# A change to a kernel

A Trainium2 kernel in Tile. Each change is traced through the code before it is run; then its result is given, and at the end why.

## The inputs

The reference program's inputs, by name, type and shape:

~~~text
L0_attn_hidden_states: float32 [8, 256, 256]
L0_attn_Wq: float32 [2048, 256]
L0_attn_Wk: float32 [2048, 256]
L0_attn_Wv: float32 [2048, 256]
L0_attn_Wg: float32 [2048, 256]
L0_attn_Wo: float32 [256, 2048]
L0_attn_Ws1: float32 [16, 256]
L0_attn_Ws2: float32 [1024, 16]
L0_attn_bs2: float32 [1024]
L0_attn_g_norm_weight: float32 [128]
L0_ffn_gate_W_packed: int32 [2048, 128]
L0_ffn_gate_scales: float32 [2048, 8]
L0_ffn_up_W_packed: int32 [2048, 128]
L0_ffn_up_scales: float32 [2048, 8]
L0_ffn_down_W_packed: int32 [256, 1024]
L0_ffn_down_scales: float32 [256, 64]
~~~

## The kernel

This version passes the check below. Lines that stand in the diff are not repeated here, as marked.

~~~python
from contextlib import ExitStack
import numpy as np
import concourse.bass as bass
import concourse.tile as tile
from concourse import mybir
from concourse._compat import with_exitstack
from concourse.masks import make_identity, make_upper_triangular
F32 = mybir.dt.float32
I32 = mybir.dt.int32
AF = mybir.ActivationFunctionType
ALU = mybir.AluOpType
AX = mybir.AxisListType
PSUM = bass.MemoryType.PSUM
P = 128
B, T, D = 8, 256, 256
H, DK, M = 16, 128, 64
MLP = 2048
NQ = MLP // 32 // 8
NTOK = B * T
G = 512
NG = NTOK // G
TC = G // P
EPS = 1e-5
CLAMP = 32.0
# ... lines 25 to 30 stand in the diff
    const = ctx.enter_context(tc.tile_pool(name="const", bufs=1))
# ... lines 32 to 42 stand in the diff
    mask = const.tile([P, 3 * P], F32, tag="mask", name="mask")
    tri, ones = mask[:, 0:P], mask[:, P : 2 * P]
    nhalf = const.tile([P, TC], F32, tag="nhalf", name="nhalf")
    bm2 = const.tile([P, 1], F32, tag="bm2", name="bm2")
    bm6 = const.tile([P, 1], F32, tag="bm6", name="bm6")
    cos = const.tile([P, T], F32, tag="cos", name="cos")
    sin = const.tile([P, T], F32, tag="sin", name="sin")
    w_s1 = const.tile([P, 2, 64], F32, tag="w_s1", name="w_s1")
    w_s2 = const.tile([64, H * M], F32, tag="w_s2", name="w_s2")
    one_at = const.tile([64, 1], F32, tag="one_at", name="one_at")
    gw = const.tile([P, 1], F32, tag="gw", name="gw")
    w_o = const.tile([P, H, D], F32, tag="w_o", name="w_o")
    w_gate = const.tile([P, 2, MLP], F32, tag="w_gate", name="w_gate")
    w_up = const.tile([P, 2, MLP], F32, tag="w_up", name="w_up")
# ... lines 57 to 62 stand in the diff
            out=res[:, g * TC : (g + 1) * TC, :],
# ... lines 64 to 72 stand in the diff
    for r in (0, 32):
# ... lines 74 to 83 stand in the diff
    make_upper_triangular(nc, mask[:, 2 * P : 3 * P])
    nc.gpsimd.memset(nhalf, -0.5)
# ... lines 86 to 91 stand in the diff
        rstd = ln.tile([P, TC], F32, tag="rstd", name="rstd")
        for i in range(TC):
            nc.vector.bn_stats(st[:, i, :], res[:, g * TC + i, :])
# ... lines 95 to 100 stand in the diff
                nc.vector.tensor_scalar(
                    xn[:, i, :], res[:, g * TC + h + i, :], mv[:, h + i, 0:1],
                    rstd[:, h + i : h + i + 1], ALU.subtract, ALU.mult,
                )
            yield
            ps = bank()
            for c in range(2):
                for i in range(2):
                    nc.tensor.transpose(
                        ps[:, (2 * c + i) * P : (2 * c + i + 1) * P], xn[:, i, c::2], ident
# ... lines 111 to 194 stand in the diff
                for i in (0, 2):
                    ffn_down(g, q, i)
# ... lines 197 to 202 stand in the diff
        for h in range(0, H, 4):
            nc.sync.dma_start(out=w_o[:, h : h + 4, :], in_=a["wo"][:, h : h + 4, :])
            nc.gpsimd.tensor_scalar(
                w_o[:, h : h + 4, :], w_o[:, h : h + 4, :], gw, 0.5, ALU.mult, ALU.mult
            )
    def low_rank(g):
        rT = p1.tile([64, G], F32, tag="rT", name="rT")
        ps = bank()
        for c in range(2):
            nc.tensor.matmul(
                ps[0:64, :], lhsT=w_s1[:, c, :], rhs=xT[:, c, g * G : (g + 1) * G],
                start=c == 0, stop=c == 1,
# ... lines 215 to 241 stand in the diff
            nc.tensor.matmul(ps[:, ts], lhsT=rT[0:17, ts], rhs=w_s2[0:17, ms], start=True, stop=True)
# ... lines 243 to 311 stand in the diff
                )
                nc.tensor.matmul(
                    ok[:, 2 * b + 1, mj], lhsT=at[:, P : 2 * P], rhs=es[:, 2 * b, mj],
                    start=True, stop=False,
                )
                nc.tensor.matmul(
# ... lines 318 to 486 stand in the diff
        np.arange(0, DK, 2, dtype=np.float32) / np.float32(DK)
    )
    ang = (pos[None, :] * inv[:, None].astype(np.float32)).astype(np.float32)
    c, s = np.cos(ang).astype(np.float32), np.sin(ang).astype(np.float32)
    return np.concatenate([c, c]), np.concatenate([-s, s])
def _layout(x):
    c = np.ascontiguousarray
    half = MLP // 2
    def pairs(ws):
        w = np.stack([w.T.reshape(P, 2, H // 2, 2 * DK) for w in ws])
        return c(w.transpose(3, 1, 0, 2, 4))
    def packed_in(w):
        return c(w.reshape(half, 2, -1).transpose(2, 1, 0).reshape(-1, MLP))
    cos, sin = _tables()
    n = {k: np.asarray(v) for k, v in x.items()}
    at, ff = "L0_attn_", "L0_ffn_"
    return {
        "x": c(n[at + "hidden_states"].reshape(NTOK, D)),
        "wqkvg": pairs([n[at + w] for w in ("Wq", "Wk", "Wv", "Wg")]),
        "wo": c(n[at + "Wo"].T.reshape(H, DK, D).transpose(1, 0, 2)),
        "ws1": c(np.pad(n[at + "Ws1"].T.reshape(P, 2, 1, 16), [(0, 0)] * 3 + [(0, 16)]).repeat(2, 2).reshape(P, 128)),
        "one_at": (np.arange(64) % 32 == 16).astype(np.float32).reshape(64, 1),
        "ws2": c(n[at + "Ws2"].T),
        "bs2": c(n[at + "bs2"].reshape(1, H * M)),
        "gw": c(n[at + "g_norm_weight"].reshape(DK, 1)),
        "gate": packed_in(n[ff + "gate_W_packed"]),
        "gate_s": packed_in(n[ff + "gate_scales"]),
        "up": packed_in(n[ff + "up_W_packed"]),
        "up_s": packed_in(n[ff + "up_scales"]),
        "down": c(n[ff + "down_W_packed"].T.reshape(8, P, D).transpose(1, 0, 2).reshape(P, MLP)),
        "down_s": c(n[ff + "down_scales"].T.reshape(8, NQ, D).transpose(1, 0, 2).reshape(NQ, MLP)),
        "cos": c(cos),
        "sin": c(sin),
    }
def kernel(**inputs):
    import concourse.bacc as bacc
    from concourse.bass_utils import run_bass_kernel_spmd
    nc = bacc.Bacc("TRN2", target_bir_lowering=False, num_devices=1)
    arrays, aps = {}, {}
    for name, v in _layout(inputs).items():
        key = f"in_{name}_dram"
        arrays[key] = v
        aps[name] = nc.dram_tensor(key, v.shape, mybir.dt.from_np(v.dtype), kind="ExternalInput").ap()
    out = nc.dram_tensor("out_0_dram", (NTOK, D), F32, kind="ExternalOutput").ap()
    with tile.TileContext(nc) as tc:
        layer_kernel(tc, aps, out)
    r = run_bass_kernel_spmd(nc, [arrays], core_ids=[0])
    return r.results[0]["out_0_dram"].reshape(B, T, D)
~~~

## The check

Each version is built for the chip and then run in the instruction-level simulator with its race detector on. The run must end, and the outputs must be finite and agree with the reference within bounds. A version can fail by a data race, a semaphore race, a deadlock, NaN or inf, wrong values, a read of memory that it has not written, or a refusal by the build. The simulator fills memory that was never written with NaN and refuses most reads of bytes that still belong to an earlier tile. Tile gives a tile its slot at its first write; tiles of one tag take their slots in the order in which the code first writes them, while other ready work may be reordered; a deadlock over slots is found when the kernel is built.

## Change 1, to the kernel above

~~~diff
--- before.py
+++ after.py
@@ -25,6 +25,23 @@
 SCALE = DK ** -0.5
 GELU_C = 0.7978845608028654
 GELU_A = 0.044715
+POS = {
+    "scores": (0.0, 0.04),
+    "turn": 0.07,
+    "softmax": 0.15,
+    "weights": (0.19, 0.22),
+    "low": 0.2,
+    "states": 0.3,
+    "outputs": (0.3, 0.36),
+    "back": (0.55, 0.6),
+    "close": (0.1, 0.25),
+    "rope": (0.4, 0.5, 0.6, 0.7),
+    "sums": 0.55,
+    "vg": (0.12, 0.33, 0.45, 0.65),
+}
+NORMS = {1: 1, 3: 2, 5: 3}
+LAST = [1.8, 2.0]
+DUE = [3, 6, 6, 7, 8, 9, 10, 11, 12, 12, 13, 14, 15, 16, 17, 18, 18, 19, 20, 21, 22, 23, 24]
 @with_exitstack
 def layer_kernel(ctx: ExitStack, tc: tile.TileContext, a: dict, out: bass.AP):
     nc = tc.nc
@@ -32,11 +49,35 @@
     ps_p = ctx.enter_context(tc.tile_pool(name="ps", bufs=8, space=PSUM))
     ln = ctx.enter_context(tc.tile_pool(name="ln", bufs=1))
     ff = ctx.enter_context(tc.tile_pool(name="ff", bufs=2))
-    aw = ctx.enter_context(tc.tile_pool(name="aw", bufs=2))
+    de = ctx.enter_context(tc.tile_pool(name="de", bufs=1))
+    aw = ctx.enter_context(tc.tile_pool(name="aw", bufs=1))
     p1 = ctx.enter_context(tc.tile_pool(name="p1", bufs=1))
     p2 = ctx.enter_context(tc.tile_pool(name="p2", bufs=2))
+    chains = []
+    held = {}
+    def need(*gens):
+        while any(c in chains for c in gens):
+            tick()
+    def tick():
+        for c in list(chains):
+            if next(c, chains) is chains:
+                chains.remove(c)
+    def new(pool, shape, tag, bufs=1, dtype=F32):
+        users = held.setdefault(tag, [])
+        if len(users) >= bufs:
+            need(*users[-bufs])
+        t = pool.tile(shape, dtype, tag=tag, name=tag, bufs=bufs)
+        users.append([])
+        at_tag[id(t)] = t, users[-1]
+        return t
+    at_tag = {}
+    def chain(gen, *tiles):
+        chains.append(gen)
+        for t in tiles:
+            at_tag[id(t)][1].append(gen)
+        return gen
     def bank():
-        return ps_p.tile([P, 512], F32, tag="ps", name="ps")
+        return new(ps_p, [P, 512], "ps", 8)
     res = const.tile([P, NTOK // P, D], F32, tag="res", name="res")
     xT = const.tile([P, 2, NTOK], F32, tag="xT", name="xT")
     ident = const.tile([P, P], F32, tag="ident", name="ident")
@@ -57,6 +98,7 @@
     w_down = const.tile([P, 2, MLP], F32, tag="w_down", name="w_down")
     w_dn = w_down.rearrange("p n (c d) -> p (n c) d", d=D)
     steps = [(g, hp) for g in range(NG) for hp in range(H // 2)]
+    N = len(steps)
     wts = {}
     def load_x(g):
         nc.sync.dma_start(
@@ -64,9 +106,10 @@
             in_=a["x"][g * G : (g + 1) * G, :].rearrange("(i p) d -> p i d", p=P),
         )
     def load_w(n, k):
-        w = aw.tile([P, 2, 2, 2 * DK], F32, tag=f"wts{k}", name=f"wts{k}")
-        nc.sync.dma_start(out=w, in_=a["wqkvg"][steps[n][1]][:, k : k + 2])
-        wts[n, k] = w
+        if n < N:
+            w = aw.tile([P, 2, 2, 2 * DK], F32, tag=f"wts{k}", name=f"wts{k}")
+            nc.sync.dma_start(out=w, in_=a["wqkvg"][steps[n][1]][:, k : k + 2])
+            wts[n, k] = w
     load_x(0)
     nc.sync.dma_start(out=w_s1.rearrange("p c f -> p (c f)"), in_=a["ws1"])
     nc.sync.dma_start(out=one_at, in_=a["one_at"])
@@ -74,10 +117,9 @@
         nc.sync.dma_start(out=w_s2[r : r + 16, :], in_=a["ws2"])
         nc.sync.dma_start(out=w_s2[r + 16 : r + 17, :], in_=a["bs2"])
     load_w(0, 0)
-    load_w(0, 2)
     nc.sync.dma_start(out=cos, in_=a["cos"])
     nc.sync.dma_start(out=sin, in_=a["sin"])
-    load_w(1, 0)
+    load_w(0, 2)
     make_identity(nc, ident)
     nc.gpsimd.memset(ones, 1.0)
     make_upper_triangular(nc, mask[:, 0:P])
@@ -86,6 +128,7 @@
     nc.gpsimd.memset(bm2, -2.0)
     nc.gpsimd.memset(bm6, -6.0)
     ctx.enter_context(tc.manual_schedule())
+    normed = {}
     def norm(g):
         st = ln.tile([P, TC, 6], F32, tag="st", name="st")
         mv = ln.tile([P, TC, 2], F32, tag="mv", name="mv")
@@ -95,6 +138,7 @@
             nc.vector.bn_aggr(mv[:, i, :], st[:, i, :])
         nc.vector.tensor_scalar(rstd, mv[:, :, 1], EPS, None, ALU.add)
         nc.gpsimd.tensor_tensor(rstd, rstd, nhalf, ALU.pow)
+        yield
         for h in (0, 2):
             xn = ln.tile([P, 2, D], F32, tag="xn", name="xn")
             for i in range(2):
@@ -111,84 +155,119 @@
                     )
             t = g * G + h * P
             nc.scalar.copy(xT[:, :, t : t + 2 * P], ps.rearrange("p (c t) -> p c t", c=2))
+            yield
     LD, CH = 512, 256
-    def decode():
-        for name, w in (("gate", w_gate), ("up", w_up), ("down", w_down)):
-            for l in range(0, MLP, LD):
-                pks = ff.tile([P, LD], I32, tag="f", name="pk", bufs=8)
-                scs = ff.tile([P, LD], F32, tag="f", name="sc", bufs=8)
-                nc.sync.dma_start(out=pks, in_=a[name][:, l : l + LD])
-                for r in range(8):
-                    nc.sync.dma_start(
-                        out=scs[16 * r : 16 * r + 16, :],
-                        in_=a[name + "_s"][r : r + 1, l : l + LD].to_broadcast([16, LD]),
-                    )
-                for o in range(0, LD, CH):
-                    part(pks[:, o : o + CH], scs[:, o : o + CH], w[:, :, l + o : l + o + CH])
-                    yield
-    def part(pk, sc, w):
-        u = ff.tile([P, 2, CH], I32, tag="f", name="u", bufs=8)
-        sg = ff.tile([P, 2, CH], I32, tag="f", name="sg", bufs=8)
-        nc.vector.tensor_scalar(u[:, 0, :], pk, 7, None, ALU.bitwise_and)
-        nc.vector.tensor_scalar(u[:, 1, :], pk, 4, 7, ALU.logical_shift_right, ALU.bitwise_and)
-        nc.vector.tensor_scalar(sg[:, 0, :], pk, 8, 28, ALU.bitwise_and, ALU.logical_shift_left)
-        nc.vector.tensor_scalar(sg[:, 1, :], pk, 128, 24, ALU.bitwise_and, ALU.logical_shift_left)
-        ra = ff.tile([P, 2, CH], F32, tag="f", name="ra", bufs=8)
-        rb = ff.tile([P, 2, CH], F32, tag="f", name="rb", bufs=8)
-        nc.scalar.activation(ra, u, AF.Relu, bias=bm2, scale=0.5)
-        nc.scalar.activation(rb, u, AF.Relu, bias=bm6)
-        nc.gpsimd.tensor_tensor(ra, ra, rb, ALU.add)
-        nc.vector.scalar_tensor_tensor(rb, u, 0.5, ra, ALU.mult, ALU.add)
-        nc.gpsimd.tensor_tensor(rb, rb, sc.unsqueeze(1).to_broadcast([P, 2, CH]), ALU.mult)
-        nc.vector.tensor_tensor(w.bitcast(I32), rb.bitcast(I32), sg, ALU.bitwise_xor)
+    packed = {}
+    parts = []
+    def load_packed(m):
+        if m < 12:
+            q, name = m // 3, ("gate", "up", "down")[m % 3]
+            pk = new(de, [P, LD], "pk", 2, I32)
+            sc = new(de, [P, LD], "sc", 2)
+            nc.sync.dma_start(out=pk, in_=a[name][:, q * LD : (q + 1) * LD])
+            for r in range(8):
+                nc.sync.dma_start(
+                    out=sc[16 * r : 16 * r + 16, :],
+                    in_=a[name + "_s"][r : r + 1, q * LD : (q + 1) * LD].to_broadcast([16, LD]),
+                )
+            packed[m] = pk, sc
+    def decode_next():
+        m, o = len(parts) // 2, len(parts) % 2 * CH
+        if o == 0:
+            load_packed(m + 1)
+        q, w = m // 3, (w_gate, w_up, w_down)[m % 3]
+        pks, scs = packed[m]
+        pk, sc = pks[:, o : o + CH], scs[:, o : o + CH]
+        w = w[:, :, q * LD + o : q * LD + o + CH]
+        u, sg = (new(de, [P, 2, CH], k, 1, I32) for k in ("u", "sg"))
+        ra, rb = (new(de, [P, 2, CH], k, 1) for k in ("ra", "rb"))
+        def work():
+            nc.vector.tensor_scalar(u[:, 0, :], pk, 7, None, ALU.bitwise_and)
+            nc.vector.tensor_scalar(u[:, 1, :], pk, 4, 7, ALU.logical_shift_right, ALU.bitwise_and)
+            yield
+            nc.scalar.activation(ra, u, AF.Relu, bias=bm2, scale=0.5)
+            nc.scalar.activation(rb, u, AF.Relu, bias=bm6)
+            yield
+            nc.vector.tensor_scalar(sg[:, 0, :], pk, 8, 28, ALU.bitwise_and, ALU.logical_shift_left)
+            nc.vector.tensor_scalar(sg[:, 1, :], pk, 128, 24, ALU.bitwise_and, ALU.logical_shift_left)
+            nc.gpsimd.tensor_tensor(ra, ra, rb, ALU.add)
+            yield
+            nc.vector.scalar_tensor_tensor(rb, u, 0.5, ra, ALU.mult, ALU.add)
+            yield
+            nc.gpsimd.tensor_tensor(rb, rb, sc.unsqueeze(1).to_broadcast([P, 2, CH]), ALU.mult)
+            yield
+            yield
+            nc.vector.tensor_tensor(w.bitcast(I32), rb.bitcast(I32), sg, ALU.bitwise_xor)
+        parts.append(chain(work(), pks, scs, u, sg, ra, rb))
     inter = {}
-    left = [MLP // P // 4 + H // 2 // 2] * NG
-    def added(g, i):
-        done[g, i] = done.get((g, i), 0) + 1
-        if done[g, i] == left[g]:
-            t = g * TC + i
+    done = {}
+    left = 4 + H // 2 // 2
+    def added(t):
+        done[t] = done.get(t, 0) + 1
+        if done[t] == left:
             nc.sync.dma_start(
                 out=out[t * P : (t + 2) * P, :].rearrange("(i p) d -> p i d", p=P),
                 in_=res[:, t : t + 2, :],
             )
-    done = {}
+    def add_to(t, ps):
+        r = res[:, t : t + 2, :]
+        nc.vector.tensor_tensor(r, ps, r, ALU.add)
+        added(t)
+        yield
     def ffn_block(g, n):
         gs = slice(g * G, (g + 1) * G)
         ns = slice(n * P, (n + 1) * P)
-        pg = bank()
+        if g == 0 and n % 4 == 0:
+            while len(parts) < 6 * (n // 4 + 1):
+                decode_next()
+                tick()
+            need(*parts)
+        pg = pgt = bank()
         for c in range(2):
             nc.tensor.matmul(
                 pg, lhsT=w_gate[:, c, ns], rhs=xT[:, c, gs], start=c == 0, stop=c == 1
             )
-        t = ff.tile([P, G], F32, tag="f", name="t", bufs=8)
-        nc.scalar.activation(t, pg, AF.Square)
-        nc.gpsimd.tensor_scalar(t, t, GELU_A, 1.0, ALU.mult, ALU.add)
-        nc.vector.tensor_tensor(t, pg, t, ALU.mult)
+        t = new(ff, [P, G], "t", 2)
+        def gated():
+            nc.scalar.activation(t, pg, AF.Square)
+            yield
+            nc.gpsimd.tensor_scalar(t, t, GELU_A, 1.0, ALU.mult, ALU.add)
+            yield
+            nc.vector.tensor_tensor(t, pg, t, ALU.mult)
+            yield
+            nc.scalar.activation(t, t, AF.Tanh, scale=GELU_C)
+            yield
+            nc.vector.scalar_tensor_tensor(t, t, 1.0, pg, ALU.add, ALU.mult)
+        first = chain(gated(), pgt, t)
         yield
         pu = bank()
         for c in range(2):
             nc.tensor.matmul(
                 pu, lhsT=w_up[:, c, ns], rhs=xT[:, c, gs], start=c == 0, stop=c == 1
             )
-        nc.scalar.activation(t, t, AF.Tanh, scale=GELU_C)
-        nc.vector.scalar_tensor_tensor(t, t, 1.0, pg, ALU.add, ALU.mult)
-        it = ff.tile([P, G], F32, tag="f", name="inter", bufs=8)
-        nc.vector.scalar_tensor_tensor(it, t, 0.5, pu, ALU.mult, ALU.mult)
-        inter[g, n] = it
+        it = new(ff, [P, G], "inter", 5)
+        def both():
+            while first in chains:
+                yield
+            nc.vector.scalar_tensor_tensor(it, t, 0.5, pu, ALU.mult, ALU.mult)
+            yield
+        inter[g, n] = it, chain(both(), t, it, pu)
     def ffn_down(g, q, i):
-        ps = bank().rearrange("p (i d) -> p i d", i=2)
+        need(*(inter[g, n][1] for n in range(4 * q, 4 * q + 4)))
+        pst = bank()
+        ps = pst.rearrange("p (i d) -> p i d", i=2)
         for k in range(2):
             for n in range(4 * q, 4 * q + 4):
                 nc.tensor.matmul(
-                    ps[:, k, :], lhsT=inter[g, n][:, (i + k) * P : (i + k + 1) * P],
+                    ps[:, k, :], lhsT=inter[g, n][0][:, (i + k) * P : (i + k + 1) * P],
                     rhs=w_dn[:, n, :], start=n % 4 == 0, stop=n % 4 == 3,
                 )
-        r = res[:, g * TC + i : g * TC + i + 2, :]
-        nc.vector.tensor_tensor(r, ps, r, ALU.add)
-        added(g, i)
+        chain(add_to(g * TC + i, ps), pst)
     def ffn():
-        for g in range(NG):
-            for q in range(4):
+        for q in range(4):
+            for g in range(NG):
+                for _ in normed.pop(g, ()):
+                    pass
                 for n in range(4 * q, 4 * q + 4):
                     yield from ffn_block(g, n)
                     yield
@@ -197,6 +276,7 @@
                     yield
     cos_b = cos.unsqueeze(1).to_broadcast([P, 2, T])
     sin_b = sin.unsqueeze(1).to_broadcast([P, 2, T])
+    of = {n: {} for n in range(N)}
     rTs = {}
     def load_wo():
         nc.sync.dma_start(out=gw, in_=a["gw"])
@@ -215,27 +295,12 @@
             )
         nc.scalar.activation(rT, ps[0:64, :], AF.Identity, bias=one_at)
         rTs[g] = rT
-    def rope(w, gs, tag):
-        ps = bank()
-        for c in range(2):
-            nc.tensor.matmul(ps, lhsT=w[:, c, :], rhs=xT[:, c, gs], start=c == 0, stop=c == 1)
-        y = p2.tile([P, 2, T], F32, tag=tag, name=tag)
-        z = p2.tile([P, 2, T], F32, tag="z", name="z")
-        pv = ps.rearrange("p (b t) -> p b t", b=2)
-        nc.scalar.copy(z[0:64], pv[64:128])
-        nc.scalar.copy(z[64:128], pv[0:64])
-        nc.vector.tensor_tensor(y, pv, cos_b, ALU.mult)
-        nc.gpsimd.tensor_tensor(z, z, sin_b, ALU.mult)
-        nc.gpsimd.tensor_tensor(y, y, z, ALU.add)
-        return y
-    def project_qk(n):
+    def states(n):
         g, hp = steps[n]
-        gs = slice(g * G, (g + 1) * G)
         ms = slice(hp * P, (hp + 1) * P)
-        w, rT, to = wts[n, 0], rTs[g], of[n]
-        es = to["es"] = p2.tile([P, TC, P], F32, tag="es", name="es")
-        esT = to["esT"] = p2.tile([P, G], F32, tag="esT", name="esT", bufs=3)
-        enz = to["enz"] = p2.tile([P, TC, P], F32, tag="enz", name="enz")
+        rT, to = rTs[g], of[n]
+        es = to["es"] = new(p1, [P, TC, P], "es")
+        esT = to["esT"] = new(p2, [P, G], "esT", 2)
         ps, psT = bank(), bank()
         for i in range(TC):
             ts = slice(i * P, (i + 1) * P)
@@ -243,69 +308,108 @@
             nc.tensor.matmul(
                 psT[:, ts], lhsT=w_s2[32:49, ms], rhs=rT[32:49, ts], start=True, stop=True
             )
-        for t, q in ((es.rearrange("p i m -> p (i m)"), ps), (esT, psT)):
-            nc.vector.tensor_scalar(t, q, CLAMP, -CLAMP, ALU.min, ALU.max)
-            nc.scalar.activation(t, t, AF.Exp)
+        def work():
+            both = ((es.rearrange("p i m -> p (i m)"), ps), (esT, psT))
+            for t, q in both:
+                nc.vector.tensor_scalar(t, q, CLAMP, -CLAMP, ALU.min, ALU.max)
+            yield
+            for t, q in both:
+                nc.scalar.activation(t, t, AF.Exp)
+        to["states"] = chain(work(), ps, psT, es, esT)
+    def sums(n):
+        to = of[n]
+        need(to["states"])
+        es = to["es"]
+        enz = to["enz"] = new(p1, [P, TC, P], "enz")
+        pst = bank()
+        ps = pst.rearrange("p (i m) -> p i m", m=P)
+        nc.tensor.matmul(ps[:, 0::2, :], lhsT=tri, rhs=es[:, 0::2, :], start=True, stop=True)
+        nc.tensor.matmul(ps[:, 1::2, :], lhsT=ones, rhs=es[:, 0::2, :], start=True, stop=False)
+        nc.tensor.matmul(ps[:, 1::2, :], lhsT=tri, rhs=es[:, 1::2, :], start=False, stop=True)
+        def work():
+            for i in range(TC):
+                nc.vector.reciprocal(enz[:, i, :], ps[:, i, :])
+                yield
+        to["sums"] = chain(work(), pst, enz)
+    def rope(n, j, which):
+        g, hp = steps[n]
+        w = wts[n, 0][:, which, :, j * DK : (j + 1) * DK]
+        ps = bank()
+        for c in range(2):
+            nc.tensor.matmul(
+                ps, lhsT=w[:, c, :], rhs=xT[:, c, g * G : (g + 1) * G], start=c == 0, stop=c == 1
+            )
+        tag = "qk"[which]
+        y = new(p2, [P, 2, T], tag, 2)
+        z = new(p2, [P, 2, T], "z", 2)
+        pv = ps.rearrange("p (b t) -> p b t", b=2)
+        def work():
+            nc.scalar.copy(z[0:64], pv[64:128])
+            nc.scalar.copy(z[64:128], pv[0:64])
+            nc.vector.tensor_tensor(y, pv, cos_b, ALU.mult)
+            yield
+            nc.gpsimd.tensor_tensor(z, z, sin_b, ALU.mult)
+            nc.gpsimd.tensor_tensor(y, y, z, ALU.add)
+        of[n][tag, j] = y, chain(work(), ps, y, z)
+    def value(n, i):
+        to = of[n]
+        if i == 0:
+            to["v"] = new(p2, [P, TC, 2 * DK], "v", 2)
+        v, (pst, ps) = to["v"], vg(n, 0, i)
+        def work():
+            nc.scalar.copy(v[:, i : i + 2, :], ps)
+            yield
+        to["v", i] = chain(work(), pst, v)
+    def gate(n, i):
+        to = of[n]
+        if i == 0:
+            to["sg"] = new(p2, [P, TC, 2 * DK], "sgate", 2)
+        s, (pst, ps) = to["sg"][:, i : i + 2, :], vg(n, 1, i)
+        def work():
+            nc.scalar.activation(s, ps, AF.Tanh, scale=0.5)
+            yield
+            nc.vector.scalar_tensor_tensor(s, s, 1.0, ps, ALU.add, ALU.mult)
+        to["sg", i] = chain(work(), pst, to["sg"])
+    def vg(n, which, i):
+        g, w = steps[n][0], wts[n, 2]
+        pst = bank()
+        ps = pst.rearrange("p (i d) -> p i d", i=2)
+        for k in range(2):
+            tt = slice(g * G + (i + k) * P, g * G + (i + k + 1) * P)
+            for c in range(2):
+                nc.tensor.matmul(
+                    ps[:, k, :], lhsT=xT[:, c, tt], rhs=w[:, which, c, :],
+                    start=c == 0, stop=c == 1,
+                )
+        return pst, ps
+    def masked(ts, pss):
+        for t, ps in zip(ts, pss):
+            nc.vector.tensor_tensor(t, ps[:, 0 : 3 * P], mask, ALU.mult)
         yield
-        to["q"], to["k"] = [], []
-        for j in range(2):
-            js = slice(j * DK, (j + 1) * DK)
-            to["q"].append(rope(w[:, 0, :, js], gs, "q"))
-            yield
-            to["k"].append(rope(w[:, 1, :, js], gs, "k"))
-            yield
-            if j == 0:
-                ps = bank().rearrange("p (i m) -> p i m", m=P)
-                nc.tensor.matmul(ps[:, 0::2, :], lhsT=tri, rhs=es[:, 0::2, :], start=True, stop=True)
-                nc.tensor.matmul(ps[:, 1::2, :], lhsT=ones, rhs=es[:, 0::2, :], start=True, stop=False)
-                nc.tensor.matmul(ps[:, 1::2, :], lhsT=tri, rhs=es[:, 1::2, :], start=False, stop=True)
-                for i in range(TC):
-                    nc.vector.reciprocal(enz[:, i, :], ps[:, i, :])
-                yield
-    def project_vg(n):
-        g, hp = steps[n]
-        w, to = wts[n, 2], of[n]
-        v = to["v"] = p2.tile([P, TC, 2 * DK], F32, tag="v", name="v")
-        sg = to["sg"] = p2.tile([P, TC, 2 * DK], F32, tag="sgate", name="sgate")
-        for which in (0, 1):
-            for i in range(0, TC, 2):
-                ps = bank().rearrange("p (i d) -> p i d", i=2)
-                for k in range(2):
-                    tt = slice(g * G + (i + k) * P, g * G + (i + k + 1) * P)
-                    for c in range(2):
-                        nc.tensor.matmul(
-                            ps[:, k, :], lhsT=xT[:, c, tt], rhs=w[:, which, c, :],
-                            start=c == 0, stop=c == 1,
-                        )
-                if which == 0:
-                    nc.scalar.copy(v[:, i : i + 2, :], ps)
-                else:
-                    s = sg[:, i : i + 2, :]
-                    nc.scalar.activation(s, ps, AF.Tanh, scale=0.5)
-                    nc.vector.scalar_tensor_tensor(s, s, 1.0, ps, ALU.add, ALU.mult)
-                yield
-    def scores(n):
-        q, k = of[n]["q"], of[n]["k"]
-        ats = of[n]["at"] = {}
+    def scores(n, j):
+        (q, qc), (k, kc) = of[n]["q", j], of[n]["k", j]
+        need(qc, kc)
+        pss, ats = [], []
+        for b in range(2):
+            ps = bank()
+            nc.tensor.matmul(
+                ps[:, 0:T], lhsT=k[:, b, 0:P], rhs=q[:, b, :], start=True, stop=True
+            )
+            nc.tensor.matmul(
+                ps[:, T : T + P], lhsT=k[:, b, P:T], rhs=q[:, b, P:T], start=True, stop=True
+            )
+            pss.append(ps)
+            ats.append(new(p2, [P, 3 * P], "at", 5))
+        of[n]["at", j] = ats, chain(masked(ats, pss), *ats, *pss)
+    def softmax(n):
+        to = of[n]
+        need(to["at", 0][1], to["at", 1][1], to["sums"])
+        es, enz = to["es"], to["enz"]
+        okt = bank()
+        ok = okt.rearrange("p (i m) -> p i m", m=P)
         for j in range(2):
             for b in range(2):
-                ps = bank()
-                nc.tensor.matmul(
-                    ps[:, 0:T], lhsT=k[j][:, b, 0:P], rhs=q[j][:, b, :], start=True, stop=True
-                )
-                nc.tensor.matmul(
-                    ps[:, T : T + P], lhsT=k[j][:, b, P:T], rhs=q[j][:, b, P:T],
-                    start=True, stop=True,
-                )
-                at = p2.tile([P, 3 * P], F32, tag="at", name="at", bufs=5)
-                nc.vector.tensor_tensor(at, ps[:, 0 : 3 * P], mask, ALU.mult)
-                ats[j, b] = at
-    def softmax(n):
-        ats, es, enz = of[n]["at"], of[n]["es"], of[n]["enz"]
-        ok = bank().rearrange("p (i m) -> p i m", m=P)
-        for j in range(2):
-            for b in range(2):
-                at, mj = ats[j, b], slice(j * M, (j + 1) * M)
+                at, mj = to["at", j][0][b], slice(j * M, (j + 1) * M)
                 nc.tensor.matmul(
                     ok[:, 2 * b, mj], lhsT=at[:, 0:P], rhs=es[:, 2 * b, mj],
                     start=True, stop=True,
@@ -318,169 +422,194 @@
                     ok[:, 2 * b + 1, mj], lhsT=at[:, 2 * P : 3 * P], rhs=es[:, 2 * b + 1, mj],
                     start=False, stop=True,
                 )
-        pr = of[n]["pr"] = p1.tile([P, TC * 2, M], F32, tag="pr", name="pr")
+        pr = to["pr"] = new(p1, [P, TC * 2, M], "pr")
         prf = pr.rearrange("p k m -> p (k m)")
         enzf = enz.rearrange("p i m -> p (i m)")
-        mx = p2.tile([P, TC * 2], F32, tag="mx", name="mx")
-        sm = p2.tile([P, TC * 2], F32, tag="smx", name="smx")
-        nc.vector.tensor_tensor(prf, ok.rearrange("p i m -> p (i m)"), enzf, ALU.mult)
-        nc.vector.tensor_reduce(mx, pr, AX.X, ALU.max)
-        nc.gpsimd.tensor_tensor(
-            pr, pr, mx.unsqueeze(2).to_broadcast([P, TC * 2, M]), ALU.subtract
-        )
-        nc.scalar.activation(prf, prf, AF.Exp, scale=SCALE)
-        nc.vector.tensor_reduce(sm, pr, AX.X, ALU.add)
-        nc.vector.reciprocal(sm, sm)
-        nc.gpsimd.tensor_tensor(prf, prf, enzf, ALU.mult)
-        nc.vector.tensor_tensor(
-            pr, pr, sm.unsqueeze(2).to_broadcast([P, TC * 2, M]), ALU.mult
-        )
+        mx = new(p2, [P, TC * 2], "mx", 2)
+        sm = new(p2, [P, TC * 2], "smx", 2)
+        eps = to["eps"] = new(p2, [P, TC * 2], "eps", 2)
+        def work():
+            nc.vector.tensor_tensor(prf, ok.rearrange("p i m -> p (i m)"), enzf, ALU.mult)
+            nc.vector.tensor_reduce(mx, pr, AX.X, ALU.max)
+            yield
+            nc.gpsimd.tensor_tensor(
+                pr, pr, mx.unsqueeze(2).to_broadcast([P, TC * 2, M]), ALU.subtract
+            )
+            yield
+            nc.scalar.activation(prf, prf, AF.Exp, scale=SCALE)
+            yield
+            nc.vector.tensor_reduce(sm, pr, AX.X, ALU.add)
+            nc.vector.scalar_tensor_tensor(eps, sm, EPS, sm, ALU.mult, ALU.mult)
+            yield
+            nc.gpsimd.tensor_tensor(prf, prf, enzf, ALU.mult)
+        to["softmax"] = chain(work(), okt, enz, pr, mx, sm, eps)
     def turn(n):
-        prf = of[n]["pr"].rearrange("p k m -> p (k m)")
+        to = of[n]
+        need(to["softmax"])
+        prf = to["pr"].rearrange("p k m -> p (k m)")
         ps = bank()
         for i in range(TC):
             nc.tensor.transpose(ps[:, i * P : (i + 1) * P], prf[:, i * P : (i + 1) * P], ident)
-        prT = of[n]["prT"] = p1.tile([P, G], F32, tag="prT", name="prT")
-        nc.scalar.copy(prT, ps)
-    def weights(n):
-        prT, esT = of[n]["prT"], of[n]["esT"]
-        wt = of[n]["wt"] = {}
+        prT = to["prT"] = new(p1, [P, G], "prT")
+        def work():
+            nc.scalar.copy(prT, ps)
+            yield
+        to["turn"] = chain(work(), ps, prT, to["pr"])
+    def weights(n, b):
+        to = of[n]
+        need(to["turn"])
+        prT, esT = to["prT"], to["esT"]
+        pss, wt = [bank(), bank()], []
+        t0 = b * T
+        for j in range(2):
+            wt.append(new(p2, [P, 3 * P], "at", 5))
+        for j in range(2):
+            mj = slice(j * M, (j + 1) * M)
+            nc.tensor.matmul(
+                pss[j][:, 0:T], lhsT=esT[mj, t0 : t0 + P], rhs=prT[mj, t0 : t0 + T],
+                start=True, stop=True,
+            )
+            nc.tensor.matmul(
+                pss[j][:, T : T + P], lhsT=esT[mj, t0 + P : t0 + T], rhs=prT[mj, t0 + P : t0 + T],
+                start=True, stop=True,
+            )
+        to["wt", b] = wt, chain(masked(wt, pss), *wt, *pss)
+    def outputs(n, j):
+        to = of[n]
+        need(to["wt", 0][1], to["wt", 1][1], *(to[k, i] for k in ("v", "sg") for i in (0, 2)))
+        v, sg, eps = to["v"], to["sg"], to["eps"]
+        pot = bank()
+        po = pot.rearrange("p (i d) -> p i d", d=DK)
         for b in range(2):
-            for j in range(2):
-                mj, t0 = slice(j * M, (j + 1) * M), b * T
-                ps = bank()
-                nc.tensor.matmul(
-                    ps[:, 0:T], lhsT=esT[mj, t0 : t0 + P], rhs=prT[mj, t0 : t0 + T],
-                    start=True, stop=True,
-                )
-                nc.tensor.matmul(
-                    ps[:, T : T + P], lhsT=esT[mj, t0 + P : t0 + T], rhs=prT[mj, t0 + P : t0 + T],
-                    start=True, stop=True,
-                )
-                wt[j, b] = p2.tile([P, 3 * P], F32, tag="at", name="wt", bufs=5)
-                nc.vector.tensor_tensor(wt[j, b], ps[:, 0 : 3 * P], mask, ALU.mult)
-    def outputs(n):
-        wt, v, sg = of[n]["wt"], of[n]["v"], of[n]["sg"]
-        ogs = of[n]["og"] = []
-        for j in range(2):
-            po = bank().rearrange("p (i d) -> p i d", d=DK)
-            for b in range(2):
-                w = wt[j, b]
-                v0 = v[:, 2 * b, j * DK : (j + 1) * DK]
-                v1 = v[:, 2 * b + 1, j * DK : (j + 1) * DK]
-                nc.tensor.matmul(po[:, 2 * b, :], lhsT=w[:, 0:P], rhs=v0, start=True, stop=True)
-                nc.tensor.matmul(
-                    po[:, 2 * b + 1, :], lhsT=w[:, P : 2 * P], rhs=v0, start=True, stop=False
-                )
-                nc.tensor.matmul(
-                    po[:, 2 * b + 1, :], lhsT=w[:, 2 * P : 3 * P], rhs=v1, start=False, stop=True
-                )
-            ss = p2.tile([P, TC], F32, tag="ss", name="ss")
-            og = p2.tile([P, TC, DK], F32, tag="og", name="og")
+            w = to["wt", b][0][j]
+            v0 = v[:, 2 * b, j * DK : (j + 1) * DK]
+            v1 = v[:, 2 * b + 1, j * DK : (j + 1) * DK]
+            nc.tensor.matmul(po[:, 2 * b, :], lhsT=w[:, 0:P], rhs=v0, start=True, stop=True)
+            nc.tensor.matmul(
+                po[:, 2 * b + 1, :], lhsT=w[:, P : 2 * P], rhs=v0, start=True, stop=False
+            )
+            nc.tensor.matmul(
+                po[:, 2 * b + 1, :], lhsT=w[:, 2 * P : 3 * P], rhs=v1, start=False, stop=True
+            )
+        ss = new(p2, [P, TC], "ss", 2)
+        og = new(p2, [P, TC, DK], "og", 2)
+        def work():
             for i in range(TC):
                 nc.scalar.activation(
                     og[:, i, :], po[:, i, :], AF.Square, accum_out=ss[:, i : i + 1]
                 )
-            nc.vector.tensor_scalar(ss, ss, 1.0 / DK, EPS, ALU.mult, ALU.add)
+            yield
+            nc.vector.scalar_tensor_tensor(ss, ss, 1.0 / DK, eps[:, j::2], ALU.mult, ALU.add)
             nc.gpsimd.tensor_tensor(ss, ss, nhalf, ALU.pow)
+            yield
+            yield
             for i in range(TC):
                 nc.vector.scalar_tensor_tensor(
                     og[:, i, :], po[:, i, :], ss[:, i : i + 1],
                     sg[:, i, j * DK : (j + 1) * DK], ALU.mult, ALU.mult,
                 )
-            ogs.append(og)
-    def turn_back(n):
-        ogT = of[n]["ogT"] = []
-        for j in range(2):
-            ps = bank()
-            for i in range(TC):
-                nc.tensor.transpose(ps[:, i * P : (i + 1) * P], of[n]["og"][j][:, i, :], ident)
-            to = p2.tile([P, G], F32, tag="ogT", name="ogT", bufs=4)
-            nc.scalar.copy(to, ps)
-            ogT.append(to)
-    def close(n):
+        to["og", j] = og, chain(work(), pot, ss, og, eps, sg)
+    def turn_back(n, j):
+        og, c = of[n]["og", j]
+        need(c)
+        ps = bank()
+        for i in range(TC):
+            nc.tensor.transpose(ps[:, i * P : (i + 1) * P], og[:, i, :], ident)
+        ogT = new(p2, [P, G], "ogT", 4)
+        def work():
+            nc.scalar.copy(ogT, ps)
+            yield
+        of[n]["ogT", j] = ogT, chain(work(), ps, ogT)
+    def close(n, i):
         g, hp = steps[n]
-        ogT = of[n - 1]["ogT"] + of[n]["ogT"]
-        for i in range(0, TC, 2):
-            ps = bank().rearrange("p (i d) -> p i d", i=2)
-            for k in range(2):
-                for hh in range(4):
-                    nc.tensor.matmul(
-                        ps[:, k, :], lhsT=ogT[hh][:, (i + k) * P : (i + k + 1) * P],
-                        rhs=w_o[:, (hp // 2) * 4 + hh, :], start=hh == 0, stop=hh == 3,
-                    )
-            r = res[:, g * TC + i : g * TC + i + 2, :]
-            nc.vector.tensor_tensor(r, ps, r, ALU.add)
-            added(g, i)
-            yield
-    N = len(steps)
-    of = {n: {} for n in range(N)}
-    DEC, FIRST = 3, 8
+        ogT = [of[m]["ogT", j] for m in (n - 1, n) for j in range(2)]
+        need(*(c for _, c in ogT))
+        pst = bank()
+        ps = pst.rearrange("p (i d) -> p i d", i=2)
+        for k in range(2):
+            for hh in range(4):
+                nc.tensor.matmul(
+                    ps[:, k, :], lhsT=ogT[hh][0][:, (i + k) * P : (i + k + 1) * P],
+                    rhs=w_o[:, (hp // 2) * 4 + hh, :], start=hh == 0, stop=hh == 3,
+                )
+        chain(add_to(g * TC + i, ps), pst)
+    FIRST = 2
     banks = NG * (MLP // P * 2 + 8)
-    weight = [0.0] * FIRST + [1.0] * (N - 1 - FIRST) + [1.5, 2.0]
-    decoding, feeding = decode(), ffn()
-    fed = 0
+    weight = [0.0] * FIRST + [1.0] * (N - 1 - FIRST) + LAST
+    feeding = ffn()
+    due = DUE
+    def norm_part(it):
+        next(it, None)
     for _ in norm(0):
         pass
+    load_packed(0)
     low_rank(0)
-    for _ in project_qk(0):
-        pass
+    states(0)
+    tick()
+    for j in range(2):
+        for which in range(2):
+            rope(0, j, which)
+            tick()
+            if j == 0 and which == 1:
+                sums(0)
+                tick()
+    load_w(1, 0)
     load_wo()
-    closing = iter(())
+    fed = 0
+    norms = {}
+    sent = 0
     for n in range(N + 1):
-        side = []
-        if n + 2 < N:
-            load_w(n + 2, 0)
-        if n + 1 < N:
-            load_w(n + 1, 2)
+        at = []
+        def put(place, f, *args):
+            at.append((place, len(at), f, args))
         if n < N:
             g, hp = steps[n]
-            if g + 1 < NG:
-                if hp == 0:
-                    load_x(g + 1)
-                if hp == 5:
-                    side += [norm(g + 1)] * 3
+            if n + 1 < N:
                 if hp == 7:
-                    low_rank(g + 1)
-        if n + 1 < N:
-            side += [project_qk(n + 1)] * 6
-        if n < N:
-            side += [project_vg(n)] * 4
+                    put(POS["low"], low_rank, g + 1)
+                put(POS["states"], states, n + 1)
+                for k, (j, which) in enumerate(((0, 0), (0, 1), (1, 0), (1, 1))):
+                    put(POS["rope"][k], rope, n + 1, j, which)
+                put(POS["rope"][3], load_w, n + 2, 0)
+                put(POS["sums"], sums, n + 1)
+            for k, (f, i) in enumerate(((value, 0), (value, 2), (gate, 0), (gate, 2))):
+                put(POS["vg"][k], f, n, i)
+            put(POS["vg"][3], load_w, n + 1, 2)
+            for j in range(2):
+                put(POS["scores"][j], scores, n, j)
+            put(POS["softmax"], softmax, n)
+            gn = NORMS.get(n)
+            if gn:
+                put(0.0, load_x, gn)
+                it = norm(gn)
+                normed[gn] = it
+                for k in range(5):
+                    put(0.3 + 0.12 * k, norm_part, it)
+        if n:
+            put(POS["turn"], turn, n - 1)
+            for k in range(2):
+                put(POS["weights"][k], weights, n - 1, k)
+                put(POS["outputs"][k], outputs, n - 1, k)
+                put(POS["back"][k], turn_back, n - 1, k)
+            if n % 2 == 1 and n > 1:
+                for k in range(2):
+                    put(POS["close"][k], close, n - 2, 2 * k)
+            if n == N:
+                for k in range(2):
+                    put(2.0, close, N - 1, 2 * k)
         upto = round(banks * sum(weight[: n + 1]) / sum(weight))
-        extra = [closing] * 2 + [feeding] * (upto - fed) + [decoding] * (DEC * (n < FIRST))
+        for k in range(upto - fed):
+            put((k + 0.5) / (upto - fed), lambda: next(feeding, None))
         fed = upto
-        closing = iter(())
-        mixed = [((i + 0.5) / len(x), k, x[i]) for k, x in enumerate((extra, side)) for i in range(len(x))]
-        order = [x for _, _, x in sorted(mixed, key=lambda e: e[:2])]
-        sent = 0
-        def fill(share):
-            nonlocal sent
-            upto = round(share * len(order))
-            for x in order[sent:upto]:
-                next(x, None)
-            sent = max(sent, upto)
-        if n < N:
-            scores(n)
-        fill(0.12)
-        if n:
-            turn(n - 1)
-        fill(0.2)
-        if n < N:
-            softmax(n)
-        fill(0.4)
-        if n:
-            weights(n - 1)
-        fill(0.52)
-        if n:
-            outputs(n - 1)
-        fill(0.9)
-        if n:
-            turn_back(n - 1)
-        fill(1.0)
-        if n and (n - 1) % 2 == 1:
-            closing = close(n - 1)
-    for _ in closing:
-        pass
+        upto = due[n] if n < len(due) else 24
+        for k in range(sent, upto):
+            put((k - sent + 0.3) / (upto - sent), lambda k=k: k < len(parts) or decode_next())
+        sent = max(sent, upto)
+        for _, _, f, args in sorted(at, key=lambda e: e[:2]):
+            f(*args)
+            tick()
+    while chains:
+        tick()
 def _tables():
     pos = np.arange(T, dtype=np.float32)
     inv = np.float32(1.0) / np.float32(10000.0) ** (
~~~

### Trace

1. The diff, hunk by hunk.
- Constants: adds POS, NORMS, LAST and DUE.
- Pools: adds `de`, and `aw` goes to one buffer. Adds `new`, `need`, `tick`, `chain`; `bank()` now goes through `new` with 8 PSUM slots.
- Loads: `load_w` gains a guard; `load_w(1, 0)` moves behind the first ropes.
- `norm`: extra yields.
- Decode: `decode`/`part` become `load_packed`/`decode_next`, with tags pk, sc, u, sg, ra, rb.
- Feed-forward: `q` becomes the outer loop and `g` the inner; tags t (2) and inter (5).
- Attention: each stage but `low_rank` splits into immediate matmuls and a chained tail; softmax gains `eps`.
- Driver: sorted `put` places replace `fill`.

2. Tick mechanics. Can `need` return before a chain's last instruction is emitted? `if next(c, chains) is chains: chains.remove(c)` removes a generator only once it is exhausted, so its code is all out. Chain bodies call neither `new` nor `need`, so no generator re-enters itself. `both()` polls `first in chains`, and `first` stands earlier in the list. These helpers hold.

3. Slots with one buffer. `es(n+1)` is taken at place 0.3 of step n; its predecessor's last reads are the softmax(n) matmuls at 0.15. `enz(n+1)` at 0.55 waits for the softmax chain, because `chain(work(), okt, enz, pr, mx, sm, eps)` registers it. `pr(n)` is taken at 0.15, after `turn(n-1)` at 0.07 has read the old one. `prT` lasts from 0.07 to 0.22. For `wts0`, `put(POS["rope"][3], load_w, n + 2, 0)` sorts behind the rope at the same place; for `wts2`, the load sorts behind `gate(n, 2)`. `rT` is replaced at hp 7, after its last `states` ran one step earlier. No slot cycle appears here.

4. Tag `at`, five slots. Step n writes four score tiles, then four weight tiles. The second weight tile takes the first score tile's slot, and softmax at 0.15 has already emitted its reads; weights start at 0.19. Next step's second score tile takes the first weight tile's slot, last read by `outputs` at 0.36. That closes in emission order.

5. Softmax algebra. The division by `sm` is gone. Unnormalised output is `sm` times the old one, so the norm needs `EPS*sm*sm`; `nc.vector.scalar_tensor_tensor(eps, sm, EPS, sm, ALU.mult, ALU.mult)` gives that. The index is k = 2i + j, and `eps[:, j::2]` picks four columns, matching `ss` [P, 4]. All operands are in SBUF. The values agree.

6. Pace of the feed-forward. `banks` = 4 × (16 × 2 + 8) = 160. Weights total 29 + 1.8 + 2.0 = 32.8. Cumulative calls are round(4.88) = 5 after n = 2, round(9.76) = 10 after n = 3, 15 after n = 4. One (q, g) uses eight calls for four blocks and two for `ffn_down`. Group 1 therefore starts at call 11 (n = 4), after norm(1) in n = 1; group 2 at call 21 (n = 6), after norm(2) in n = 3; group 3 at call 31 (n = 8), after norm(3) in n = 5. `xT` is ready each time. The last call is number 160, in n = 32.

7. Are the gate and up weights decoded before a block reads them? `m // 3` gives q, and each q has three names with two halves, so six parts. `while len(parts) < 6 * (n // 4 + 1)` forces six before block 0, twelve before block 4. Decode q writes `w[:, :, q * LD + o : q * LD + o + CH]`, columns 512q to 512q + 511. Blocks 4q to 4q + 3 read `w_gate[:, c, ns]` with ns in exactly those columns. These two match.

8. Does the same hold for `w_down`? Its reader is `rhs=w_dn[:, n, :]`, with `w_dn = w_down.rearrange("p n (c d) -> p (n c) d", d=D)`. Here d = 256 and c = 8, so index nn is plane nn // 8, columns 256 × (nn % 8) onward. For q = 0 the reader takes nn = 0, 1, 2, 3: plane 0, columns 0 to 1023. Decode m = 2 (q = 0, down) writes columns 0 to 511 of both planes, that is nn = 0, 1, 8, 9. So nn = 2 and 3 (plane 0, columns 512 to 1023) belong to m = 5, parts 10 and 11.

9. Could parts 10 and 11 already be emitted when `ffn_down(0, 0, 0)` runs? It is call 9, in n = 3. DUE begins 3, 6, 6, 7, so at most seven parts exist by the end of n = 3; the forced loop at block 0 asks for only six. Part 10 comes when DUE reaches 11, at n = 7, and part 11 at n = 8. `need(*(inter[g, n][1] ...))` waits for the inter chains only. Nothing decodes more down columns sooner.

10. Could some other write fill those bytes? `w_down` lies in `const`, and the visible code writes it only through the `bitwise_xor` at the end of `work()`. The left-out lines 74 to 83 and 86 to 91 are partly restored as diff context, which shows mask and constant memsets only; what remains unprinted cannot be checked. Removed `decode()` finished every name for all columns, with `DEC, FIRST = 3, 8` giving 24 parts before any feed-forward call; that ordering is what the new q-interleaving takes away for the down matrix.

11. Could the host layout make the chunk right after all? `"down"` reshapes to (8, P, D) and flattens c-major, so columns 512q hold c = 2q and 2q + 1 for both nibble planes. `packed_in` puts even intermediates in blocks 0 to 7 and odd ones in 8 to 15, so block 2 pairs with plane 0, c = 2. The read of nn = 2 is the numerically correct weight, merely not yet decoded. The mismatch stands.

12. What happens at the read: the PE takes `w_dn[:, 2, :]` as its moving operand in program order ahead of the VectorE write. Dependency tracking orders that later write behind the read, so no race arises; the read simply meets bytes nobody has written.

13. Remaining places. `inter` has five slots and four tiles per (q, g), whose reads are all emitted before the next group's second block. `sg` and `v` have two slots, and step n + 2 follows `outputs(n)`. `ogT` has four slots: pair n - 1, n is closed in step n + 2 at 0.1 and 0.25, before `back` at 0.55. None adds a fault.

14. Weighing. Slots, banks and algebra close; the early read of `w_down` columns 512 to 1023 follows on every schedule, from step counts alone. It is expected first as a read of never-written memory in `ffn_down(0, 0, 0)`; should the report name the NaN instead, the cause is the same.

Verdict before the run: it reads memory that it has not written, or goes out of bounds (chance of passing: 4 in 100).

### Result

The version read memory that it had not written, or went out of bounds.

~~~text
RuntimeError: Attempt to read data for sbuf tensor w_down_95 (id: 22) accessed memory that's uninitialized
~~~

## Trying a fix

Steps 8 and 9 of the trace found this fault: the message's `w_down_95` is `w_down`, whose columns 512 to 1023 are parts 10 and 11, unwritten at call 9. A repair can decode both down chunks behind each half plane before its readers. Ordering the chunks leaves the packed layout alone.

~~~diff
--- before.py
+++ after.py
@@ -159,8 +159,13 @@
     LD, CH = 512, 256
     packed = {}
+    pieces = [
+        (0, 0), (0, 1), (0, 2), (1, 2), (1, 0), (1, 1),
+        (2, 2), (3, 2), (2, 0), (2, 1), (3, 0), (3, 1),
+    ]
     parts = []
     def load_packed(m):
         if m < 12:
-            q, name = m // 3, ("gate", "up", "down")[m % 3]
+            q, which = pieces[m]
+            name = ("gate", "up", "down")[which]
             pk = new(de, [P, LD], "pk", 2, I32)
             sc = new(de, [P, LD], "sc", 2)
@@ -176,5 +181,6 @@
         if o == 0:
             load_packed(m + 1)
-        q, w = m // 3, (w_gate, w_up, w_down)[m % 3]
+        q, which = pieces[m]
+        w = (w_gate, w_up, w_down)[which]
         pks, scs = packed[m]
         pk, sc = pks[:, o : o + CH], scs[:, o : o + CH]
@@ -219,5 +225,5 @@
         ns = slice(n * P, (n + 1) * P)
         if g == 0 and n % 4 == 0:
-            while len(parts) < 6 * (n // 4 + 1):
+            while len(parts) < (8, 16, 20, 24)[n // 4]:
                 decode_next()
                 tick()
~~~

Eight parts cover gate 0, up 0 and down 0 and 1; sixteen add gate 1, up 1 and down 2 and 3; twenty and twenty-four finish the gate and up chunks. Every reader then follows its writer, and no tile grows. The loop now forces two extra parts in n = 2 and up to three in n = 10, through the same slots. A later fault that the stop hid is the main risk. Chance of passing: 86 in 100.

The patched version passed the check.

The run confirms that the down chunks now precede their readers; no run tested the `pieces` order or the new counts alone, and the patched version was not run on a chip. The patch cures the fault. It gives up the even six parts a quarter. "up to three in n = 10" is false: call 41 ties with the thirteenth part at 0.3 and sorts first, so the loop forces four.

## Why change 1 failed

The deciding rule is the check's own: most reads, this matmul's included, must meet bytes that an earlier instruction wrote to the same tile. The wait in `ffn_down` covers only the `inter` chains, and the forced loop counted parts without asking which down blocks they hold.

The block indices are the same in the passing kernel. There `DEC, FIRST = 3, 8` issued all 24 parts before any feed-forward call.

By the code a chip would be harmed too: the matmul precedes the decode and would use stale bytes. Not run.

The trace in hindsight. Steps 8 and 9 decided it, and their numbers hold when recounted.

Step 10 is false in "partly restored", "mask and constant memsets only" and "what remains unprinted cannot be checked". The hunks print lines 74 to 83 and 86 to 91 in full, including loads of `w_s2`, `cos`, `sin` and the `load_w` calls; none writes `w_down`. The finding therefore rests on no unseen line. Step 4 misplaces one read: the first weight tile has j = 0, so `outputs` last reads it at 0.3, not 0.36; the order still closes.

The result settles step 14's doubt: the read is reported, not a NaN. The patched version passed, so no second fault showed behind the first.

To carry over. When a decode is split into chunks interleaved with its consumers, map each chunk through every rearranged view that reads it, separately for each matrix, and check that the reader's block set is contained in the set decoded so far.
